# A change to a kernel

A Trainium2 kernel in raw Bass. Each change is traced through the code before it is run; then its result is given, and at the end why.

## The inputs

From the reference program:

~~~python
kernel_name = 'mk_xattn_seq_d2_seqx_r4_21ef65'
~~~

The reference program's inputs, by name, type and shape:

~~~text
x: float32 [4, 512, 320]
ctx_2048: float32 [4, 1024, 512]
fside_S_0: float32 [512]
L0_xattn_W_q: float32 [320, 320]
L0_xattn_W_k: float32 [512, 320]
L0_xattn_W_v: float32 [512, 320]
L0_xattn_W_k_ip: float32 [512, 320]
L0_xattn_W_v_ip: float32 [512, 320]
L0_xattn_W_out: float32 [320, 320]
L0_xattn_b_out: float32 [320]
L1_xattn_Wq: float32 [320, 320]
L1_xattn_Wk: float32 [320, 512]
L1_xattn_Wv: float32 [320, 512]
L1_xattn_Wk_ip: float32 [320, 512]
L1_xattn_Wv_ip: float32 [320, 512]
L1_xattn_Wo: float32 [320, 320]
L1_xattn_bo: float32 [320]
~~~

## The kernel

This version passes the check below. Parts that the changes do not touch are left out, as marked.

~~~python
import math
from collections import Counter, deque
from contextlib import ExitStack
import concourse.bass as bass
from concourse import mybir
ALU = mybir.AluOpType
ACT = mybir.ActivationFunctionType
F32 = mybir.dt.float32
F32R = mybir.dt.float32r
BF16 = mybir.dt.bfloat16
AX_X = mybir.AxisListType.X
P = 128
HEADS = 20
GROUP = 2
RING = 5
EPS = 1e-12
LOWEST = -3.0e38
SEM_SCALE = 0.5
LAG_UNITS = 124
WINDOW = 4
PRODUCTS = 6
IP, TEXT1 = 4, 77
KEY_EDGE = (IP, TEXT1)
Q_RUNS = ((0, 3, 0), (3, 5, 1), (5, 6, 2))
K_RUNS = ((0, 3), (3, 5), (5, 6))
VH = 22
VCOLS = 2 * VH
SEG = 256
V_SLOTS = 2
V1 = 33
CTX_COL = 17
SUM_COL = (16, 32)
P_SLOTS = 4
E_SLOTS = 3
SPACING = 2
BACKLOG = 5
MAX_SPAN = {"lead": (8, 4), "woven": (12, 9), "tail": (8, 14)}
ROWS_BEHIND = {"lead": 1, "woven": 3, "tail": 6}
BATCHES, PARTS = 4, 2
B, SQ, D, E, T = BATCHES * PARTS, 512 // PARTS, 320, 512, 1024
DH = D // HEADS
SCALE = float(DH) ** -0.5
NM = -(-D // P)
NE = E // P
NT = T // P
ST = SQ // P
HS = HEADS * ST
NG = HEADS // GROUP
MW = [min(P, D - P * m) for m in range(NM)]
UNITS = [(layer, b) for layer in range(2) for b in range(B)]
UNIT_KEYS = 2
NU = NT // UNIT_KEYS
LAST = 2 * B - 1
BLOCKS = [(P * m // DH, (P * m + MW[m]) // DH) for m in range(NM)]
PER_GROUP = GROUP * NU
def unit_sequence():
    groups, number, units = [], {}, []
    total = B * NG * PER_GROUP
    def add(layer, i):
        k, r = divmod(i, PER_GROUP)
        x = (layer * B + k // NG, k % NG)
        if x not in number:
            number[x] = len(groups)
            groups.append(x)
        units.append((number[x], x[0], x[1] * GROUP + r // NU, r % NU))
    for i in range(total + LAG_UNITS):
        if i < total:
            add(0, i)
        if i >= LAG_UNITS:
            add(1, i - LAG_UNITS)
    return groups, units
class Pause:
    def __init__(self, count):
        self.count = count
class Order:
    def __init__(self):
        self.steps, self.count, self.nth = [], Counter(), {}
        self.job, self.bank, self.bank_turn, self.before = {}, {}, {}, {}
        self.banks = deque(["spare", "score1", "av0", "acc0", "acc1", "acc2", "acc3"])
        self.latest_job = dict.fromkeys(self.banks, -1)
        self.note = {}
    def add(self, *step):
        self.steps.append(step)
        self.nth[step] = self.count[step[0]]
        self.count[step[0]] += 1
    def open_job(self, *key):
        self.banks.rotate(-1)
        bank = self.banks[0]
        self.job[key] = len(self.job)
        self.bank[key] = bank
        self.before[key] = self.latest_job[bank]
        self.latest_job[bank] = self.job[key]
        return self.job[key]
def plan():
    o = Order()
    seq, chunks = unit_sequence()
# ... lines 97 to 99 left out
    for n, (g, _, _, _) in enumerate(chunks):
# ... lines 101 to 104 left out
    tail = upper[-1] + 1
# ... lines 106 to 108 left out
    def window_of(n):
        return max(w for w, at in enumerate(windows) if at <= n)
    def phase(n):
        return "lead" if n < woven else "woven" if n < tail else "tail"
    now = [0]
    later, urgent, topq, bgq, current = deque(), deque(), deque(), deque(), []
    done = dict(part=[0, 0], splits=0, vst=0, xout=[0] * NM, ctx=-1, x_in=-1, wo=-1, w=-1)
    pieces, slot_no = deque(), [0]
    def put_off(*steps):
        for step in steps:
            pieces.append((slot_no[0] + 2, step))
    def drain():
        while pieces:
            o.add(*pieces.popleft()[1])
    def settle():
        while later:
            later.popleft()[1]()
# ... lines 126 to 130 left out
        def first():
            o.add("split_hi", u, m, key, i)
        later.append((now[0] + 1, first))
        def lower():
            o.add("lower", u, m, key, i)
            done["part"][i % 2] += 1
            o.note[{"edge": "k"}.get(key[0], key[0]) + "_split", u, m] = tuple(done["part"])
        later.append((now[0] + (2 if phase(now[0]) == "lead" else 3), lower))
    def project_q(u):
        def w_loads():
            o.add("wq_loads", u)
        def w_split():
            o.note["wq_split", u] = done["x_in"]
            o.add("wq_split", u)
            put_off(*[("wq_split_lo", u, i) for i in range(2)])
        def x_loads():
            o.note["x_loads", u] = tuple(done["xout"])
            o.add("x_loads", u)
        def x_split():
            o.note["x_split", u] = done["x_in"]
            o.add("x_split", u)
            put_off(*[("x_split_lo", u, i) for i in range(2)])
        def q_task(m):
            def go():
                drain()
                job = o.open_job("q", u, m)
                for k in range(NM):
                    o.add("q", u, m, k)
                    if k < NM - 1:
                        yield
                done["x_in"] = job
                split(u, m, ("q", u, m))
            return go
        q = [(NM, q_task(m)) for m in range(NM)]
        if UNITS[u][0] == 0:
            return [w_loads, x_loads, Pause(1), w_split, x_split, Pause(1)] + q
        first, second = close(u - B)
        return [w_loads] + first + [w_split] + second + [lambda: None, x_split, Pause(1)] + q
    def project_kv(u):
        layer = UNITS[u][0]
        def loads():
            o.note["kv_loads", u] = max(done["w"], done["ctx"])
            o.add("kv_loads", u)
            if u == B:
                o.add("edge_loads", u)
        tasks = [loads, Pause(3)]
        def k_task(m, half):
            def go():
                job = o.open_job("k", u, m, half)
                for k in range(NE):
                    o.add("k", u, m, half, k)
                    if k < NE - 1:
                        yield
                done["w"] = done["ctx"] = job
                split(u, m, ("k", u, m, half))
            return go
        def edge_task(m):
            def go():
                job = o.open_job("edge", u, m)
                for k in range(NE):
                    o.add("edge", u, m, k)
                    if k < NE - 1:
                        yield
                done["w"] = done["ctx"] = job
                split(u, m, ("edge", u, m))
            return go
# ... lines 197 to 199 left out
        def ip_squares():
            o.add("ip_squares", u)
        def ip_norm():
            o.open_job("ip_norm", u)
            o.add("ip_norm", u)
        def ip_values():
            done["w"] = done["ctx"] = o.open_job("ip_values", u)
            o.add("ip_values", u)
        def ip_scale():
            o.note["ip_scale", u] = done["w"]
            o.add("ip_scale", u)
        def v_loads():
            o.note["v_loads", u] = done["w"]
            o.add("v_loads", u)
# ... lines 214 to 217 left out
            def go():
                job = o.open_job("v", u, blk)
                for k in range(NE):
                    if k == NE - 1:
                        drain()
                    o.add("v", u, blk, k)
                    if k < NE - 1:
                        yield
                put_off(("v_hi", u, blk), ("v_rest", u, blk), *([("v_first", blk)] if u == 0 else []))
                done["w"] = done["ctx"] = job
                done["vst"] += 1
                o.note["v_done", u] = done["vst"]
# ... lines 230 to 232 left out
    def load_qk(g):
        o.add("load_qk", g)
    def load_v(g):
        drain()
        o.add("load_v", g)
    def maxima(g):
        def half_task(j, st, half):
            def go():
                o.open_job("max", g, j, st, half)
                o.add("max", g, j, st, half)
            return go
        def rows_task():
            if ("neg_parts", g) not in o.nth:
                settle()
            o.open_job("max_rows", g)
            o.add("max_rows", g)
            rows_done.add(g)
        def neg_task():
            o.add("neg", g)
            if g < 1:
                o.add("neg_parts", g)
                rows_task()
            else:
                later.append((now[0] + 1, lambda: o.add("neg_parts", g)))
                urgent.append((min(now[0] + ROWS_BEHIND[phase(start_of[g])], max(now[0] + 1, start_of[g] - 5)), rows_task))
        return [half_task(j, st, half) for j in range(GROUP) for st in range(ST) for half in range(2)] + [neg_task]
    def close(u):
        layer, b = UNITS[u]
        def fuse():
            drain()
            o.add("fuse_root", u)
        def fuse_exp(i):
            def go():
                o.add("fuse_exp", u, i)
            return go
        def fuse_probs(i):
            def go():
                o.add("fuse_probs", u, i)
            return go
        def idle():
            pass
        fusing = [fuse, idle] + [fuse_exp(i) for i in range(4)] + [idle] + [fuse_probs(i) for i in range(3)]
        def probs_rows():
            o.open_job("probs_rows", u)
            o.add("probs_rows", u)
        def w_loads():
            o.add("wo_loads", u)
        def w_split():
            drain()
            o.note["wo_split", u] = done["wo"]
            o.add("wo_split", u)
            put_off(*[("wo_split_lo", u, i) for i in range(2)])
# ... lines 285 to 287 left out
        def turn(m):
            def go():
                o.open_job("turn", u, m)
                steps = ST + 1 if layer == 0 else 1
                for k in range(steps):
                    o.add("turn", u, m, k)
                    if k < steps - 1:
                        yield
            return go
        def residual(m):
            o.add("residual", u, m)
        tasks += [lambda m=m: residual(m) for m in range(NM)]
        tasks += [(ST + 1 if layer == 0 else 1, turn(m)) for m in range(NM)]
        def finish(m):
            def go():
                drain()
                job = o.open_job("finish", u, m)
                for k in range(NM):
                    o.add("finish", u, m, k)
                    if k < NM - 1:
                        yield
                done["wo"] = job
                done["xout"][m] += 1
            return go
# ... lines 312 to 329 left out
    def run_all(*tasks):
        bgq.extend(tasks)
        while topq or bgq or current:
            run_step()
    def steps_of(tasks):
        return sum(t[0] if isinstance(t, tuple) else 1 for t in tasks if not isinstance(t, Pause))
# ... lines 336 to 342 left out
        layer = UNITS[u][0]
# ... lines 344 to 350 left out
    def due_of(u):
        return window_of(loads_from[place[(u, 0)]]) - (u < 2 * B - 1)
    def turn_head(u, h):
        if h == 0:
            drain()
        o.open_job("turn_head", u, h)
        o.add("turn_head", u, h)
# ... lines 358 to 394 left out
    def add_job(tasks, deadline, side="q"):
        jobs.append([deadline, deque(tasks), side, 0])
    blocks_seen = []
    def last_block(m):
        if ("finish", LAST - 1, NM - 1, NM - 1) not in o.nth:
            urgent.append((now[0] + 4, lambda: last_block(m)))
            return
        put_off(*[("combine_block", LAST, m, i) for i in range(4)])
        blocks_seen.append(m)
        if blocks_seen != list(range(m + 1)):
            raise RuntimeError(blocks_seen)
        if m < NM - 1:
            urgent.append((now[0] + 7, lambda: last_turn(m)))
        if m == 0:
            o.add("wo_loads", LAST)
    def last_turn(m):
        drain()
        o.open_job("turn", LAST, m)
        o.add("turn", LAST, m, 0)
        if m == 0:
            close(LAST)[1][0]()
        if m == NM - 2:
            for x in range(NM):
                o.add("residual", LAST, x)
    def last_close():
        o.open_job("turn", LAST, NM - 1)
        for m in range(NM):
            o.open_job("finish", LAST, m)
        for m in range(NM):
            for k in range(NM - 1):
                o.add("finish", LAST, m, k)
        drain()
        o.add("turn", LAST, NM - 1, 0)
        for m in range(NM):
            o.add("finish", LAST, m, NM - 1)
    def unit_done(u):
        layer, b = UNITS[u]
        if u == LAST:
            last_block(NM - 1)
            return
        put_off(*[("combine", u, i) for i in range(3 if layer == 0 else 7)])
        if layer == 0:
            add_job(project_q(B + b), due_of(B + b))
            if b + 2 < B:
                add_job(project_q(b + 2), due_of(b + 2))
            if b % PARTS == 1 and b + 3 < B:
                add_job(project_kv(b + 3), due_of(b + 3), "kv")
            if b % PARTS == 0 and b + 2 < B:
                add_job(project_kv(B + b + 2), due_of(B + b + 2), "kv")
        else:
            first, second = close(u)
            if u < LAST - 1:
                add_job(first + second, window_of(start_of[place[(u, 0)]] + 16 * PER_GROUP * NG // PER_GROUP))
            else:
                add_job(first + second, window_of(start_of[place[(LAST, 0)]] + 24))
    def last_group(deadline, tasks):
        return deadline - sum(t.count for t in tasks if isinstance(t, Pause))
# ... lines 452 to 454 left out
        for d, tasks, _, ready in sorted(jobs, key=lambda x: x[0]):
# ... lines 456 to 500 left out
    def score_to(n):
        while scored[0] < min(n, len(chunks) - 1):
            scored[0] += 1
            g = chunks[scored[0]][0]
            while g not in rows_done:
                if not (current or topq or bgq or urgent and urgent[0][0] <= now[0]):
                    forced.append((now[0], g))
                    urgent[0] = (now[0], urgent[0][1])
                run_step()
            o.add("score", scored[0])
    def low_to(n):
        while lowered[0] < min(n, scored[0]):
            lowered[0] += 1
            o.add("low", lowered[0])
    def rows_of(n):
        _, u, h, c = chunks[n]
        if n < 0 or UNITS[u][0] == 0 or c < NU - 1:
            return
        o.add("l1_rows", n)
        urgent.append((n + 3, lambda: turn_head(u, h)))
        if u == LAST and h + 1 in [end for _, end in BLOCKS[:-1]]:
            urgent.append((n + 5, lambda: last_block([end for _, end in BLOCKS].index(h + 1))))
        if h == HEADS - 1:
            urgent.append((n + 3, lambda: unit_done(u)))
    def hook(limit):
        while later and later[0][0] <= now[0]:
            later.popleft()[1]()
        slot_no[0] += 1
        if pieces and pieces[0][0] <= slot_no[0]:
            o.add(*pieces.popleft()[1])
        for _ in range(limit):
            if not current:
                due = bool(urgent and urgent[0][0] <= now[0])
                if not due and not topq and not bgq:
                    return
                if slot_no[0] < bank_ended.get(o.banks[-1], -SPACING) + SPACING and len(topq) + len(bgq) + due < BACKLOG:
                    return
            jobs_so_far = len(o.job)
            run_step()
            if not current and jobs_so_far:
                bank_ended[o.banks[0]] = slot_no[0]
# ... lines 542 to 567 left out
        layer, b = UNITS[u]
# ... lines 569 to 645 left out
    run_all(*[t for job in jobs for t in job[1] if not isinstance(t, Pause)])
    last_close()
    settle()
    drain()
    return o, seq, chunks, tail
def cross_attention_pair(nc, a, out):
    o, seq, chunks, tail = plan()
    nth, job, bank_of, before, note = o.nth, o.job, o.bank, o.before, o.note
    layer_of = [UNITS[u][0] for _, u, _, _ in chunks]
    on_pool = [layer_of[n] == 1 and (n < tail or n % 8 != 4) for n in range(len(chunks))]
    low_nth, seen = [], [0, 0]
    for n in range(len(chunks)):
        seen[on_pool[n]] += 1
        low_nth.append(seen[on_pool[n]])
    heads0, heads1 = [0], [0]
    for n in range(len(chunks)):
        ends = chunks[n][3] == NU - 1
        heads0.append(heads0[-1] + (ends and layer_of[n] == 0))
        heads1.append(heads1[-1] + (ends and layer_of[n] == 1))
    group_nth = [sum(1 for x in range(g) if x % RING == g % RING) + 1 for g in range(len(seq))]
    qk_ready = [16 * 3 * x for x in group_nth]
    score_name = ["score0" if n < tail + 3 or (n - tail) % 2 else "acc1" for n in range(len(chunks))]
# ... lines 668 to 682 left out
    with ctx:
        def sb(name, shape, dt=F32):
            return ctx.enter_context(nc.sbuf_tensor(name, shape, dt))
        def psum(name):
            return ctx.enter_context(nc.psum_tensor(name, [P, 512], F32))
        def sem(name):
            return ctx.enter_context(nc.semaphore(name))
        def scratch(name, shape, dt):
            return nc.dram_tensor(name, shape, dt, kind="Internal").ap()
# ... lines 692 to 719 left out
        prob = sb("prob", [P, E_SLOTS, 512])
# ... lines 721 to 724 left out
        MR = GROUP * ST
# ... lines 726 to 731 left out
        heads_out = [sb(f"heads_out{l}", [P, ST, HEADS, n]) for l, n in enumerate((VH, 2 * DH + 2))]
# ... lines 733 to 749 left out
        attn = sb("attn", [P, ST, HEADS, DH])
        w4 = sb("w4", [P, HS * IP])
        small = sb("small", [P, 6, HS])
        FUSED, TURNED = HS * IP, NM * SQ
# ... lines 754 to 756 left out
        acc_all = ctx.enter_context(nc.psum_tensor("acc", [P, 4, 512], F32))
# ... lines 758 to 788 left out
        s_main = sem("products_done")
        s_acc = sem("mix_in_psum")
        s_bg = sem("job_in_psum")
        s_exp = sem("prob_exp_done")
# ... lines 793 to 797 left out
        s_free = sem("job_out_of_psum")
        s_rows = sem("rows_out_of_psum_into_ring")
        s_low = [sem("prob_lo_dve"), sem("prob_lo_pool")]
# ... lines 801 to 813 left out
        s_comb = sem("combine_steps")
# ... lines 815 to 819 left out
        s_first_v = sem("first_values_copied")
        x_nth = {s[1]: i for i, s in enumerate([s for s in o.steps if s[0] == "x_split"])}
        unit_nth = {s[1]: i for i, s in enumerate([s for s in o.steps if s[0] == "x_loads"])}
        wq_nth = {s[1]: i for i, s in enumerate([s for s in o.steps if s[0] == "wq_loads"])}
        wo_nth = {s[1]: i for i, s in enumerate([s for s in o.steps if s[0] == "wo_loads"])}
        turn_nth = {s[1:3]: i for i, s in enumerate([s for s in o.steps if s[0] == "turn" and s[3] == (ST if UNITS[s[1]][0] == 0 else 0)])}
        kv_unit_nth = {s[1]: i for i, s in enumerate([s for s in o.steps if s[0] == "kv_loads"])}
        split_i = {s[3]: s[4] for s in o.steps if s[0] == "split"}
        close0 = {s[1]: i for i, s in enumerate([s for s in o.steps if s[0] == "fuse_root"])}
        comb_base, comb_here, base = {}, {}, 0
        for s in o.steps:
            if s[0] in ("turn_head", "values"):
                comb_here[s] = base
            if s[0] == "combine":
                comb_base.setdefault(s[1], base)
                base += 2 if s[2] == 0 else 1
            elif s[0] == "combine_block":
                comb_base.setdefault(s[1], base)
                base += 2 if s[3] == 0 else 1
        ip_nth = {s[1]: i for i, s in enumerate([s for s in o.steps if s[0] == "ip_norm"])}
        head_end = {(u, h): n for n, (g, u, h, c) in enumerate(chunks) if c == NU - 1}
        tok_last = {(UNITS[u][1] // PARTS, UNIT_KEYS * r + k): n for n, (g, u, h, r) in enumerate(chunks)
                    if UNITS[u][0] == 0 and UNITS[u][1] % PARTS == PARTS - 1 and h == HEADS - 1 for k in range(UNIT_KEYS)}
        v_nth = {key: i for i, key in enumerate([key for key in job if key[0] == "v"])}
        vc_nth = {key: i for i, key in enumerate([key for key in v_nth if UNITS[key[1]][0] == 0])}
        close_nth, x_split_done, splits_seen = {}, {}, 0
        out_side_free, side_job = {}, [None, None]
        for s in o.steps:
            kind = s[0]
# ... lines 849 to 866 left out
        def columns_of(key):
            if key[0] == "q":
                return 0, SQ
            layer = UNITS[key[1]][0]
            if key[0] == "edge":
                return 0, B // PARTS * KEY_EDGE[layer]
            return (TEXT1 if layer and key[3] == 0 else 0), (512 - IP if layer == 0 and key[3] else 512)
# ... lines 874 to 885 left out
        def v_weights(u):
            return (first_v_text, first_v_ip) if u == 0 else (w_text, w_ip)
        def kv_unit(u):
            return u - UNITS[u][1] % PARTS
        def batch_of(u):
            return UNITS[u][1] // PARTS
        def queries_of(u):
            at = SQ * (UNITS[u][1] % PARTS)
            return slice(at, at + SQ)
        COMBINED = (4, 8)
        LOW_SPLITS = {"wq_split_lo": "wq_split", "x_split_lo": "x_split", "wo_split_lo": "wo_split"}
        SPLITS = {"wq_split": ("wq", w_q_raw, w_q, wq_nth), "x_split": ("x", x_raw, x_in, x_nth), "wo_split": ("wo", w_o_raw, w_o, wo_nth)}
        LOADED = {"wq": s_wq, "x": s_x, "wo": s_wo}
        def rows_of_chunks(x):
            return [x[:, 0:NM - 1, :], x[0:MW[NM - 1], NM - 1, :]]
        def ring_of(g):
            return g % RING
# ... lines 903 to 915 left out
        def bc(v, n):
            return v.rearrange("p (x o) -> p x o", o=1).broadcast_to([P, v.shape[1], n])
        block = ctx.enter_context(nc.Block())
        @block.tensor
        def _(e):
            def bank_free(*key):
                name = bank_of[key]
                if before[key] >= 0:
                    e.wait_ge(*out_of_psum[before[key]])
                if name in ("acc2", "acc3") and heads_passed:
                    e.wait_ge(s_sq, ST * heads_passed)
                return bank[name]
            heads_passed = 0
            for s in o.steps:
# ... lines 930 to 947 left out
                elif kind == "mix":
# ... lines 949 to 980 left out
                    if s2 == 0 and k == 0:
                        e.wait_ge(s_low[0], low_nth[n])
                    v_one = VH if side == 0 else 0
                    e.matmul(out_a[:, v_one:v_one + SEG + VH], p_lo, tok_v[0:kk, c, seg, v_lo + v_one:v_lo + v_one + SEG + VH], start=False, stop=False)
# ... lines 985 to 988 left out
                    if k == 1 and s2 == 1:
                        mm.then_inc(s_main, 1)
                    elif last:
                        mm.then_inc(s_acc, 1)
                elif kind == "av1":
                    n = s[1]
# ... lines 995 to 998 left out
                    for k in range(UNIT_KEYS):
# ... lines 1000 to 1003 left out
                        queries.append(slice(k * SQ, (k + 1) * SQ))
                    e.wait_ge(s_exp, n + 1)
                    if r == 0:
                        e.wait_ge(s_v[slot], 32 * (v_turn[g] // V_SLOTS + 1))
                        if out_before[u, h]:
                            e.wait_ge(s_out, rows_out["l1_rows", head_end[out_before[u, h]]])
                        elif out_name[u, h] == "av0":
                            e.wait_ge(*out_of_psum[note["head", n]["av0"]])
                        else:
                            e.wait_ge(s_sq, ST * heads_passed - 1)
                    for k in range(UNIT_KEYS):
                        e.matmul(both[0:n_out[k], 0:SQ], weights[k], prob_hi[:, ps, queries[k]],
                                 start=r == 0 and k == 0, stop=False, skip_group_check=r > 0 or k > 0)
                    e.wait_ge(s_low[on_pool[n]], low_nth[n])
                    for k in range(UNIT_KEYS):
                        mm = e.matmul(both[0:n_out[k], 0:SQ], weights[k], prob_lo[:, ps, queries[k]], start=False,
                                      stop=r == 0 and k == 0 or r == NU - 1 and k == 1, skip_group_check=r > 0 or k > 0)
                    mm.then_inc(s_main, 1)
                elif kind == "max":
                    _, g, j, st, half = s
# ... lines 1024 to 1029 left out
                elif kind == "max_rows":
# ... lines 1031 to 1037 left out
                    for r in range(MR):
                        mm = e.matmul(bg[0:n_rows, r * P:(r + 1) * P], row_parts[:, layer, r, 0:n_rows], ident_bf[:], start=True, stop=True)
                    mm.then_inc(s_bg, 1)
                elif kind == "q":
                    _, u, m, k = s
# ... lines 1043 to 1098 left out
                elif kind == "v":
# ... lines 1100 to 1115 left out
                    if k == NE - 1:
                        mm.then_inc(s_bg, 1)
                elif kind == "turn_head":
                    _, u, h = s
# ... lines 1120 to 1122 left out
                    for st in range(ST):
                        mm = e.transpose(bg[:, st * P:st * P + w], out_rows[0:w, side, st * P:(st + 1) * P], ident[0:w, 0:w])
                    mm.then_inc(s_bg, 1)
                elif kind == "probs_rows":
                    u = s[1]
                    e.wait_ge(s_fp, 4 * close0[u] + 4)
                    bg = bank_free(*s)
                    for st in range(ST):
                        mm = e.transpose(bg[0:HEADS * IP, st * P:(st + 1) * P], fused[:, st * HEADS * IP:(st + 1) * HEADS * IP], ident[:])
                    mm.then_inc(s_bg, 1)
                elif kind == "turn":
                    _, u, m, k = s
                    layer, b = UNITS[u]
                    w = MW[m]
                    key = ("turn", u, m)
                    if k == 0:
                        e.wait_ge(s_comb, comb_base[u] + (5 * (m + 1) if u == LAST else COMBINED[layer]))
                        if layer == 0:
                            e.wait_ge(*out_of_psum[job["probs_rows", u]])
                        bank_free(*key)
                    bg = bank[bank_of[key]]
                    fl = [attn[:, st, :, :].rearrange("p h d -> p (h d)")[:, P * m:P * m + w] for st in range(ST)]
                    if layer == 1:
                        for st in range(ST):
                            mm = e.transpose(bg[0:w, st * P:(st + 1) * P], fl[st], ident[:])
                        mm.then_inc(s_bg, 1)
                    elif k == 0:
                        e.matmul(bg[0:w, 0:SQ], v_block[:, batch_of(u) % 2, P * m:P * m + w], probs_t, start=True, stop=True)
                    else:
                        st = k - 1
                        mm = e.matmul(bg[0:w, st * P:(st + 1) * P], fl[st], ident[:], start=False, stop=True, skip_group_check=True)
                        if st == ST - 1:
                            mm.then_inc(s_bg, 1)
                elif kind == "finish":
                    _, u, m, k = s
# ... lines 1158 to 1168 left out
                    if k == NM - 1:
                        mm.then_inc(s_bg, 1)
                if kind == "mix" and s[2] == 1 and s[3] == 1 and chunks[s[1]][3] == NU - 1:
                    heads_passed += 1
        @block.scalar
        def _(e):
            sq_count = 0
            for s in o.steps:
                kind = s[0]
                if kind == "score":
                    n = s[1]
                    ps, es = n % P_SLOTS, n % E_SLOTS
                    bank_s = score[n]
                    e.wait_ge(s_score, n + 1)
                    if n >= E_SLOTS:
                        m = n - E_SLOTS
                        e.wait_ge(s_low[on_pool[m]], low_nth[m])
                    e.activation(prob[:, es, :], bank_s[:, :], ACT.Exp, scale=SCALE)
                    if n >= P_SLOTS:
                        e.wait_ge(s_main, n - P_SLOTS + 1)
                    e.activation(prob_hi[:, ps, :], bank_s[:, :], ACT.Exp, scale=SCALE).then_inc(s_exp, 1)
                elif kind == "mix":
                    n, s2, k = s[1:]
                    g, u, h, r = chunks[n]
                    if r == NU - 1 and k == 1:
                        t0 = VCOLS * (1 - h % GROUP)
                        if s2 == 0:
                            e.wait_ge(s_acc, sq_count // 2 + 1)
                        else:
                            e.wait_ge(s_main, n + 1)
                        at = 0 if h % GROUP == 0 else SEG
                        if sq_count >= 4:
                            e.wait_ge(s_values, sq_count - 3)
                        e.activation(val_raw[:, sq_count % 4, :], acc[2 * s2 + v_turn[g] % 2][:, at:at + VCOLS], ACT.Copy).then_inc(s_copied, 1)
                        if sq_count:
                            e.wait_ge(s_sq, sq_count)
# ... lines 1205 to 1259 left out
                elif kind == "fuse_probs" and s[2] == 0:
                    e.wait_ge(s_fx, 9 * close0[s[1]] + 9)
                    e.activation(fused, fused, ACT.Exp).then_inc(s_f_exp, 1)
        @block.vector
        def _(e):
            for s in o.steps:
# ... lines 1266 to 1276 left out
                    e.memset(v_stage.bitcast(F32)[:], 0.0).then_inc(s_mem, 1)
                    e.memset(row_parts[:], 0.0).then_inc(s_mem, 1)
                    e.memset(max_parts[:, 1, :, :, 1], LOWEST).then_inc(s_mem, 1)
                elif kind == "constant_parts":
                    e.wait_ge(s_const, 64)
                    e.tensor_scalar(text_rows[:], ip_rows[:], -1.0, 1.0, ALU.mult, ALU.add).then_inc(s_mem, 1)
                    e.tensor_copy(ident_bf[:], ident[:]).then_inc(s_mem, 1)
                elif kind == "low":
                    n = s[1]
                    if not on_pool[n]:
                        ps, es = n % P_SLOTS, n % E_SLOTS
                        e.wait_ge(s_exp, n + 1)
                        e.tensor_tensor(prob_lo[:, ps, :], prob[:, es, :], prob_hi.bitcast(F32)[:, ps, :],
                                        ALU.subtract).then_inc(s_low[0], 1)
                elif kind == "split":
                    _, u, m, key, i = s
                    w, (lo, hi) = MW[m], columns_of(key)
                    f = part_f[0:w, i % 2, lo:hi]
                    e.wait_ge(s_bg, job[key] + 1)
# ... lines 1296 to 1308 left out
                elif kind == "ip_squares":
                    u = s[1]
                    ip_cols = ctx_t[:, :, T - IP:T]
                    for i in range(2):
                        e.wait_ge(s_ctx[i], 16 * (kv_unit_nth[u] + 1))
                    e.tensor_tensor(ip_sq[:], ip_cols, ip_cols, ALU.mult).then_inc(s_ipsq, 1)
                    e.tensor_copy(ip_rep[:], ip_cols.rearrange("p c (o n) -> p c o n", o=1).broadcast_to([P, NE, HEADS, IP])).then_inc(s_iprep, 1)
                elif kind == "ip_norm":
# ... lines 1317 to 1441 left out
                elif kind == "turn_head":
# ... lines 1443 to 1449 left out
                    e.tensor_reduce(ho[:, :, h, 0:2 * DH].rearrange("p s (w d) -> p s w d", w=2),
                                    both[:, :, :, 0:2 * DH].rearrange("p s w (k d) -> p s w d k", k=2), AX_X, ALU.add)
                    e.tensor_copy(ho[:, :, h, SUM_COL[1]:SUM_COL[1] + 2], both[:, :, :, 2 * DH]).then_inc(s_free, 1)
                elif kind == "combine":
                    _, u, piece = s
# ... lines 1455 to 1462 left out
                    if piece == 0 and layer == 0:
                        e.wait_ge(s_values, ST * heads0[head_end[u, HEADS - 1] + 1])
                        e.reciprocal(rs, ho[:, :, SUM_COL[0]]).then_inc(s_comb, 1)
                        e.tensor_copy(w4.rearrange("p (x n) -> p x n", n=IP), ho[:, :, CTX_COL:CTX_COL + IP]).then_inc(s_comb, 1)
                    elif piece == 0:
                        e.wait_ge(*out_of_psum[job["turn_head", u, HEADS - 1]])
                        e.reciprocal(rs, ho[:, :, SUM_COL[1]]).then_inc(s_comb, 1)
                        e.reciprocal(rs2, ho[:, :, SUM_COL[1] + 1]).then_inc(s_comb, 1)
                    elif piece <= ST:
                        e.wait_ge(s_comb, i0 + 1)
                        e.tensor_tensor(at, ho[:, half, 0:DH], bc(rs[:, half], DH), ALU.mult).then_inc(s_comb, 1)
                    elif piece <= 2 * ST:
                        e.wait_ge(s_comb, i0 + 2)
                        e.tensor_tensor(image, image, bc(rs2[:, half], DH), ALU.mult).then_inc(s_comb, 1)
                    else:
                        e.wait_ge(s_comb, i0 + 2 * ST + 1 + st + 1)
                        e.tensor_tensor(at, at, image, ALU.add).then_inc(s_comb, 1)
                elif kind == "combine_block":
                    _, u, m, piece = s
                    h0, h1 = BLOCKS[m]
                    i0 = comb_base[u] + 5 * m
                    ho = heads_out[1][:, :, h0:h1, :]
                    at, image = attn[:, :, h0:h1, :], ho[:, :, :, DH:2 * DH]
                    sums = [small[:, i, :].rearrange("p (s h) -> p s h", s=ST)[:, :, h0:h1] for i in (1, 2)]
                    wide = [x.rearrange("p s (h o) -> p s h o", o=1).broadcast_to([P, ST, h1 - h0, DH]) for x in sums]
                    if piece == 0:
                        e.wait_ge(*out_of_psum[job["turn_head", u, h1 - 1]])
                        for i in range(2):
                            e.reciprocal(sums[i], ho[:, :, :, SUM_COL[1] + i]).then_inc(s_comb, 1)
                    elif piece == 1:
                        e.wait_ge(s_comb, i0 + 1)
                        e.tensor_tensor(at, ho[:, :, :, 0:DH], wide[0], ALU.mult).then_inc(s_comb, 1)
                    elif piece == 2:
                        e.wait_ge(s_comb, i0 + 2)
                        e.tensor_tensor(image, image, wide[1], ALU.mult).then_inc(s_comb, 1)
                    else:
                        e.wait_ge(s_comb, i0 + 4)
                        e.tensor_tensor(at, at, image, ALU.add).then_inc(s_comb, 1)
                elif kind == "fuse_exp":
                    _, u, piece = s
                    par = u % 2
                    i0 = 9 * close0[u]
                    rs, nrm, n2 = small[:, 0, :], small[:, 3, :], small[:, 4, :]
                    fu, w4v = fused.rearrange("p (x n) -> p x n", n=IP), w4.rearrange("p (x n) -> p x n", n=IP)
                    if piece == 0:
                        e.wait_ge(s_f_root, close0[u] + 1)
                        e.wait_ge(s_comb, comb_base[u] + 2)
                        e.tensor_tensor(nrm, nrm, rs, ALU.mult).then_inc(s_fx, 1)
                        e.wait_ge(s_fx, i0 + 1)
                        e.tensor_scalar(nrm, nrm, EPS, None, ALU.max).then_inc(s_fx, 1)
                        e.wait_ge(s_fx, i0 + 2)
                        e.reciprocal(n2, nrm).then_inc(s_fx, 1)
                    elif piece == 1:
                        e.wait_ge(s_fx, i0 + 3)
                        e.tensor_tensor(n2, n2, rs, ALU.mult).then_inc(s_fx, 1)
                        e.wait_ge(s_fx, i0 + 4)
                        e.tensor_tensor(w4v, w4v, bc(n2, IP), ALU.mult).then_inc(s_fx, 1)
                    elif piece == 2:
                        e.wait_ge(s_fx, i0 + 5)
                        e.tensor_scalar(w4v, w4v, SEM_SCALE, None, ALU.mult).then_inc(s_fx, 1)
                        e.wait_ge(s_fx, i0 + 6)
                        e.scalar_tensor_tensor(fu, ip_scores[:, par, :, :, :].rearrange("p s h n -> p (s h) n"), SCALE, w4v,
                                               ALU.mult, ALU.add).then_inc(s_fx, 1)
                    else:
                        e.wait_ge(s_fx, i0 + 7)
                        e.tensor_reduce(nrm, fu, AX_X, ALU.max).then_inc(s_fx, 1)
                        e.wait_ge(s_fx, i0 + 8)
                        e.tensor_tensor(fu, fu, bc(nrm, IP), ALU.subtract).then_inc(s_fx, 1)
                elif kind == "fuse_probs":
# ... lines 1532 to 1541 left out
                    elif piece == 2:
# ... lines 1543 to 1545 left out
                        e.wait_ge(s_fp, i0 + 3)
                        e.tensor_tensor(fu, fu, bc(n2, IP), ALU.mult).then_inc(s_fp, 1)
                elif kind == "probs_rows":
                    e.wait_ge(s_bg, job[s] + 1)
                    e.tensor_copy(probs_t, bank[bank_of[s]][0:HEADS * IP, 0:SQ]).then_inc(s_free, 1)
                elif kind in LOW_SPLITS:
                    _, u, i = s
# ... lines 1553 to 1571 left out
                        e.wait_ge(s_bias, 16 * 2 * NM)
                    e.scalar_tensor_tensor(x_res[0:w, m, :], bank[bank_of[key]][0:w, 0:SQ], bias[0:w, layer, m:m + 1], x_res[0:w, m, :],
                                           ALU.add, ALU.add).then_inc(s_free, 1)
        @block.gpsimd
        def _(e):
            for s in o.steps:
                kind = s[0]
                if kind == "low":
                    n = s[1]
                    if on_pool[n]:
                        ps, es = n % P_SLOTS, n % E_SLOTS
                        e.wait_ge(s_exp, n + 1)
                        e.tensor_tensor(prob_lo[:, ps, :], prob[:, es, :], prob_hi.bitcast(F32)[:, ps, :],
                                        ALU.subtract).then_inc(s_low[1], 1)
                elif kind == "split_hi":
                    _, u, m, key, i = s
                    w, (lo, hi) = MW[m], columns_of(key)
                    e.wait_ge(s_h0, i + 1)
                    e.tensor_tensor(part_r[0:w, i % 2, lo:hi], part_f[0:w, i % 2, lo:hi], part_bf[0:w, i % 2, 0, lo:hi],
# ... lines 1591 to 1597 left out
                elif kind == "v_hi":
# ... lines 1599 to 1603 left out
                    if UNITS[u][0] == 1:
                        e.tensor_tensor(st[:, :, DH:2 * DH], v_f[0:w, i % 2, 0:D].rearrange("p (h d) -> p h d", d=DH),
                                        stf[:, :, 0:DH], ALU.subtract).then_inc(s_v3, 1)
                    else:
                        e.tensor_tensor(v_pairs[:, i % 2, :, 0:4:3, 0:DH], v_f[:, i % 2, 0:D].rearrange("p (x j d) -> p x j d", j=2, d=DH),
                                        v_pairs.bitcast(F32)[:, i % 2, :, 1:3, 0:DH], ALU.subtract).then_inc(s_v3, 1)
                elif kind == "tokens":
                    _, b, c = s
# ... lines 1612 to 1616 left out
        def _(e):
            for s in o.steps:
# ... lines 1619 to 1710 left out
                elif kind == "load_qk":
# ... lines 1712 to 1726 left out
                    e.dma_start(q_ring[0:96, slot, :, :],
                                q_scr[u, at, :, :].rearrange("(h d) i t -> (d i) h t", d=DH)).then_inc(s_qk[slot], 16)
                elif kind == "load_v":
                    g = s[1]
# ... lines 1731 to 1735 left out
                    if g in v_free:
                        e.wait_ge(s_main, v_free[g])
                    for j in range(GROUP):
                        c0 = (h0 + j) * VCOLS
# ... lines 1740 to 1751 left out
                    e.dma_start(tok_stage[:, c % 2, :], a["ctx"][b, c * P:(c + 1) * P, :]).then_inc(s_tok[c % 2], 16)
                elif kind == "load_bias":
                    for layer in range(2):
                        for m in range(NM):
                            e.dma_start(bias[0:MW[m], layer, m:m + 1], a[f"b{layer}"][P * m:P * m + MW[m], :]).then_inc(s_bias, 16)
                elif kind == "residual":
                    _, u, m = s
                    layer, b = UNITS[u]
                    w, nth_close = MW[m], close_nth[u]
                    e.wait_ge(s_comb, comb_base[u] + (5 if u == LAST else COMBINED[layer]))
                    if nth_close:
                        e.wait_ge(s_xout[m], 16 * nth_close)
                        e.wait_ge(s_lo["x"], 2 * x_split_done[s])
                    src = a["xT"][batch_of(u)][:, queries_of(u)] if layer == 0 else x1_scr[b]
                    e.dma_start(x_res[0:w, m, :], src[P * m:P * m + w, :]).then_inc(s_res[m], 16)
                elif kind == "finish" and s[3] == NM - 1:
                    _, u, m, _ = s
                    layer, b = UNITS[u]
                    w = MW[m]
# ... lines 1771 to 1780 left out
def kernel(**inputs):
# ... lines 1782 to 1786 left out
    B, S, D = x.shape
    T = c.shape[1]
# ... lines 1789 to 1809 left out
    aps = {k: nc.dram_tensor(f"in_{k}", v.shape, F32, kind="ExternalInput").ap() for k, v in arrays.items()}
    out = nc.dram_tensor("out_T", (B, D, S), F32, kind="ExternalOutput").ap()
# ... lines 1812 to 1815 left out
~~~

## The check

Each version is built for the chip and then run in the instruction-level simulator with its race detector on. The run must end, and the outputs must be finite and agree with the reference within bounds. A version can fail by a data race, a semaphore race, a deadlock, NaN or inf, wrong values, a read of memory that it has not written, or a refusal by the build. The simulator fills memory that was never written with NaN and refuses most reads of bytes that still belong to an earlier tile.

## Change 1, to the kernel above

~~~diff
--- before.py
+++ after.py
@@ -51,6 +51,8 @@
 UNIT_KEYS = 2
 NU = NT // UNIT_KEYS
 LAST = 2 * B - 1
+BY_BLOCKS = (LAST - 1, LAST)
+WHOLE_EVERY = 3
 BLOCKS = [(P * m // DH, (P * m + MW[m]) // DH) for m in range(NM)]
 PER_GROUP = GROUP * NU
 def unit_sequence():
@@ -432,7 +434,10 @@
         if u == LAST:
             last_block(NM - 1)
             return
-        put_off(*[("combine", u, i) for i in range(3 if layer == 0 else 7)])
+        if u in BY_BLOCKS:
+            put_off(*[("combine_block", u, NM - 1, i) for i in range(3)], *[("combine_sum", u, st) for st in range(ST)])
+        else:
+            put_off(*[("combine", u, i) for i in range(3 if layer == 0 else 7)])
         if layer == 0:
             add_job(project_q(B + b), due_of(B + b))
             if b + 2 < B:
@@ -518,8 +523,12 @@
             return
         o.add("l1_rows", n)
         urgent.append((n + 3, lambda: turn_head(u, h)))
-        if u == LAST and h + 1 in [end for _, end in BLOCKS[:-1]]:
-            urgent.append((n + 5, lambda: last_block([end for _, end in BLOCKS].index(h + 1))))
+        if u in BY_BLOCKS and h + 1 in [end for _, end in BLOCKS[:-1]]:
+            m = [end for _, end in BLOCKS].index(h + 1)
+            if u == LAST:
+                urgent.append((n + 5, lambda: last_block(m)))
+            else:
+                urgent.append((n + 5, lambda: put_off(*[("combine_block", u, m, i) for i in range(3)])))
         if h == HEADS - 1:
             urgent.append((n + 3, lambda: unit_done(u)))
     def hook(limit):
@@ -652,10 +661,11 @@
     o, seq, chunks, tail = plan()
     nth, job, bank_of, before, note = o.nth, o.job, o.bank, o.before, o.note
     layer_of = [UNITS[u][0] for _, u, _, _ in chunks]
-    on_pool = [layer_of[n] == 1 and (n < tail or n % 8 != 4) for n in range(len(chunks))]
+    on_pool = [layer_of[n] == 1 for n in range(len(chunks))]
+    whole = [n >= tail and (n - tail) % WHOLE_EVERY == 1 for n in range(len(chunks))]
     low_nth, seen = [], [0, 0]
     for n in range(len(chunks)):
-        seen[on_pool[n]] += 1
+        seen[on_pool[n]] += not whole[n]
         low_nth.append(seen[on_pool[n]])
     heads0, heads1 = [0], [0]
     for n in range(len(chunks)):
@@ -826,7 +836,7 @@
         kv_unit_nth = {s[1]: i for i, s in enumerate([s for s in o.steps if s[0] == "kv_loads"])}
         split_i = {s[3]: s[4] for s in o.steps if s[0] == "split"}
         close0 = {s[1]: i for i, s in enumerate([s for s in o.steps if s[0] == "fuse_root"])}
-        comb_base, comb_here, base = {}, {}, 0
+        comb_base, comb_done, comb_here, base = {}, {}, {}, 0
         for s in o.steps:
             if s[0] in ("turn_head", "values"):
                 comb_here[s] = base
@@ -834,8 +844,12 @@
                 comb_base.setdefault(s[1], base)
                 base += 2 if s[2] == 0 else 1
             elif s[0] == "combine_block":
-                comb_base.setdefault(s[1], base)
+                comb_base.setdefault(s[1:3], base)
                 base += 2 if s[3] == 0 else 1
+                comb_done[s[1:3]] = base
+            elif s[0] == "combine_sum":
+                base += 1
+                comb_done[s[1], NM - 1] = base
         ip_nth = {s[1]: i for i, s in enumerate([s for s in o.steps if s[0] == "ip_norm"])}
         head_end = {(u, h): n for n, (g, u, h, c) in enumerate(chunks) if c == NU - 1}
         tok_last = {(UNITS[u][1] // PARTS, UNIT_KEYS * r + k): n for n, (g, u, h, r) in enumerate(chunks)
@@ -1011,6 +1025,13 @@
                             e.wait_ge(*out_of_psum[note["head", n]["av0"]])
                         else:
                             e.wait_ge(s_sq, ST * heads_passed - 1)
+                    if whole[n]:
+                        for k in range(UNIT_KEYS):
+                            mm = e.matmul(both[0:n_out[k], 0:SQ], weights[k].bitcast(F32), prob[:, n % E_SLOTS, queries[k]],
+                                          start=r == 0 and k == 0, stop=r == 0 and k == 0 or r == NU - 1 and k == 1,
+                                          skip_group_check=r > 0 or k > 0)
+                        mm.then_inc(s_main, 1)
+                        continue
                     for k in range(UNIT_KEYS):
                         e.matmul(both[0:n_out[k], 0:SQ], weights[k], prob_hi[:, ps, queries[k]],
                                  start=r == 0 and k == 0, stop=False, skip_group_check=r > 0 or k > 0)
@@ -1136,7 +1157,7 @@
                     w = MW[m]
                     key = ("turn", u, m)
                     if k == 0:
-                        e.wait_ge(s_comb, comb_base[u] + (5 * (m + 1) if u == LAST else COMBINED[layer]))
+                        e.wait_ge(s_comb, comb_done[u, m if u == LAST else NM - 1] if u in BY_BLOCKS else comb_base[u] + COMBINED[layer])
                         if layer == 0:
                             e.wait_ge(*out_of_psum[job["probs_rows", u]])
                         bank_free(*key)
@@ -1182,7 +1203,13 @@
                     e.wait_ge(s_score, n + 1)
                     if n >= E_SLOTS:
                         m = n - E_SLOTS
-                        e.wait_ge(s_low[on_pool[m]], low_nth[m])
+                        if whole[m]:
+                            e.wait_ge(s_main, m + 1)
+                        else:
+                            e.wait_ge(s_low[on_pool[m]], low_nth[m])
+                    if whole[n]:
+                        e.activation(prob[:, es, :], bank_s[:, :], ACT.Exp, scale=SCALE).then_inc(s_exp, 1)
+                        continue
                     e.activation(prob[:, es, :], bank_s[:, :], ACT.Exp, scale=SCALE)
                     if n >= P_SLOTS:
                         e.wait_ge(s_main, n - P_SLOTS + 1)
@@ -1283,7 +1310,7 @@
                     e.tensor_copy(ident_bf[:], ident[:]).then_inc(s_mem, 1)
                 elif kind == "low":
                     n = s[1]
-                    if not on_pool[n]:
+                    if not on_pool[n] and not whole[n]:
                         ps, es = n % P_SLOTS, n % E_SLOTS
                         e.wait_ge(s_exp, n + 1)
                         e.tensor_tensor(prob_lo[:, ps, :], prob[:, es, :], prob_hi.bitcast(F32)[:, ps, :],
@@ -1480,7 +1507,7 @@
                 elif kind == "combine_block":
                     _, u, m, piece = s
                     h0, h1 = BLOCKS[m]
-                    i0 = comb_base[u] + 5 * m
+                    i0 = comb_base[u, m]
                     ho = heads_out[1][:, :, h0:h1, :]
                     at, image = attn[:, :, h0:h1, :], ho[:, :, :, DH:2 * DH]
                     sums = [small[:, i, :].rearrange("p (s h) -> p s h", s=ST)[:, :, h0:h1] for i in (1, 2)]
@@ -1491,13 +1518,19 @@
                             e.reciprocal(sums[i], ho[:, :, :, SUM_COL[1] + i]).then_inc(s_comb, 1)
                     elif piece == 1:
                         e.wait_ge(s_comb, i0 + 1)
-                        e.tensor_tensor(at, ho[:, :, :, 0:DH], wide[0], ALU.mult).then_inc(s_comb, 1)
+                        text = ho[:, :, :, 0:DH]
+                        e.tensor_tensor(at if u == LAST else text, text, wide[0], ALU.mult).then_inc(s_comb, 1)
                     elif piece == 2:
                         e.wait_ge(s_comb, i0 + 2)
                         e.tensor_tensor(image, image, wide[1], ALU.mult).then_inc(s_comb, 1)
                     else:
                         e.wait_ge(s_comb, i0 + 4)
                         e.tensor_tensor(at, at, image, ALU.add).then_inc(s_comb, 1)
+                elif kind == "combine_sum":
+                    _, u, st = s
+                    ho = heads_out[1][:, st, :, :]
+                    e.wait_ge(s_comb, comb_base[u, NM - 1] + 4)
+                    e.tensor_tensor(attn[:, st, :, :], ho[:, :, 0:DH], ho[:, :, DH:2 * DH], ALU.add).then_inc(s_comb, 1)
                 elif kind == "fuse_exp":
                     _, u, piece = s
                     par = u % 2
@@ -1578,7 +1611,7 @@
                 kind = s[0]
                 if kind == "low":
                     n = s[1]
-                    if on_pool[n]:
+                    if on_pool[n] and not whole[n]:
                         ps, es = n % P_SLOTS, n % E_SLOTS
                         e.wait_ge(s_exp, n + 1)
                         e.tensor_tensor(prob_lo[:, ps, :], prob[:, es, :], prob_hi.bitcast(F32)[:, ps, :],
@@ -1758,7 +1791,7 @@
                     _, u, m = s
                     layer, b = UNITS[u]
                     w, nth_close = MW[m], close_nth[u]
-                    e.wait_ge(s_comb, comb_base[u] + (5 if u == LAST else COMBINED[layer]))
+                    e.wait_ge(s_comb, comb_done[u, 0 if u == LAST else NM - 1] if u in BY_BLOCKS else comb_base[u] + COMBINED[layer])
                     if nth_close:
                         e.wait_ge(s_xout[m], 16 * nth_close)
                         e.wait_ge(s_lo["x"], 2 * x_split_done[s])
~~~

### Trace

1. The hunks, in order:
 - Constants `BY_BLOCKS` = (14, 15), since B = 8 and `LAST` = 15, and `WHOLE_EVERY` = 3.
 - `unit_done`: unit 14 gets three `combine_block` pieces for block 2, then two `combine_sum` steps.
 - `rows_of`: unit 14 gets blocks 0 and 1 early.
 - `on_pool` becomes all of layer 1; `whole` is new; `low_nth` skips whole chunks.
 - `comb_base` is keyed (u, m) for block units; `comb_done` is new.
 - TensorE `av1`: a whole chunk multiplies `prob` in fp32 and skips `prob_hi` and `prob_lo`.
 - TensorE `turn` and the `residual` load: new `s_comb` targets.
 - ScalarE `score`: one activation for a whole chunk, and a `s_main` wait where the slot's last owner was whole.
 - VectorE and GpSimd `low`: skip whole chunks.
 - `combine_block` and `combine_sum`: in-place text product, then the sum into `attn`.

2. Low counters. `seen[on_pool[n]] += not whole[n]` counts exactly the chunks that run a `low`. In the tail the chunks t, t+2, t+3, t+5 increment `s_low[1]`, while t+1 and t+4 do not. If t has count c, then t+1 stores c, t+2 stores c+1 and t+3 stores c+2. The non-whole waiters ask for their own number. The `mix` path reads `s_low[0]`, and layer 0 chunks are all off pool and never whole, because `whole` needs n >= `tail`. The VectorE share of the tail (n % 8 == 4) moves to GpSimd with its counter, and one engine per counter remains. This closes.

3. Is the fp32 `prob` slot safe? ScalarE writes `prob[:, n % 3]`. Take n = t+4, m = t+1 (whole): the reader is TensorE, and the wait is `s_main >= m+1`. `s_main` rises once per chunk: by `mm.then_inc(s_main, 1)` in `av1`, by the k == 1, s2 == 1 product in `mix`, and by the new branch before `continue`. The last increment sits on the last matmul, and matmuls complete in order, so m+1 means chunk m has been read. For n = t+5, m = t+2, the reader is the GpSimd `low`, and `s_low[1]` covers it. For n = t+1, m = t-2, whichever of the two `s_low` semaphores applies is chosen by `on_pool[m]`. No gap remains.

4. RAW on `prob` in TensorE: `e.wait_ge(s_exp, n + 1)` stands before the branch, and for a whole chunk the increment is attached to the activation that writes `prob`. ScalarE increments once in either path, so the numbering n+1 holds.

5. `prob_hi` and `prob_lo` have 4 slots. A whole chunk touches neither. Suppose n = t+5 is non-whole: its slot owner n-4 = t+1 was whole, so the last real user is t-3. ScalarE waits `s_main >= n-3`, which covers t+1 and, in TensorE order, t-3. The `low` of n waits `s_exp >= n+1`, behind that wait, so `prob_lo` is protected too.

6. Can the tighter wait lock? Exp n now needs product n-3 when n-3 is whole; before it needed only n-4. A cycle needs TensorE to wait on exp n, or on work that stands behind or depends on it, before issuing product n-3. In the tail the score banks alternate between `score0` and `acc1`, so score n+2 is the first score that would need exp n. That would require scoring five ahead of the products. The loop that sets the lookahead is left out. Non-whole exps already need product n-4, and three `prob` slots keep exps close to the lows. Nothing printed makes such a cycle, but this stays a residual risk.

7. The fp32 matmul's operands: `weights[k].bitcast(F32)` matches `prob` in F32, so both sides are fp32; the moving side is 256 columns and the output is fp32 PSUM, within one bank. The values in the ring keep the same bytes. `prob_hi + prob_lo` stands for `prob`, so one fp32 product gives the same sum as the two parts.

8. PSUM flags. At r = 0, k = 0: start is true and stop is true; k = 1 has start false with the group check skipped. The original also opened at k = 0 and closed on the low matmul with k = 0. At r = 3, k = 1 stop is true. A head mixing whole and non-whole chunks has one start at r = 0 and accumulates afterwards, since the Trainium skill's PSUM page says a matmul without `first_mm` adds where the bit is set. The `r == 0` bank waits stand before the branch.

9. Block numbering. `BLOCKS` = (0,8), (8,16), (16,20). For unit 14, block 0 at base x: piece 0 gives x+1, x+2, piece 1 x+3, piece 2 x+4. Block 1 starts at x+4 and block 2 at x+8; the two sums bring x+13, x+14. `pieces` is first in, first out, so no other combine splits a block. Waits: piece 1 asks x+1 (`sums[0]`), piece 2 x+2 (`sums[1]`), `combine_sum` asks `comb_base[14, 2] + 4` = x+12, after every product. `comb_done[14, 2]` = x+14 feeds `turn`. For unit 15, `comb_done[15, m]` equals the old base + 5(m+1), and `residual` gets the old +5.

10. Are the heads ready when a block starts? `turn_head` is queued at n+3, the block at n+5, and piece 0 waits `out_of_psum[job["turn_head", u, h1 - 1]]`. The lambda's `m` is local to one call of `rows_of`, so it is not rebound. Later heads write `ho` at h >= 8, apart from block 0's in-place products. Unit 15's first `turn_head` calls `drain()`, so the sums precede it in VectorE order, and `comb_here` counts them because `base += 1` is applied.

11. `attn` WAR against `turn` of unit 13 on TensorE. `combine_sum` has no such wait of its own. The early blocks write only `ho`, so `attn` is first touched after unit 14 ends, the same point at which the old `combine` wrote it. Between lie 80 chunks of unit 14, and the VectorE `finish` steps of unit 13, which come from jobs behind its turns, stand ahead in its stream. The left-out lines of `combine` might have held a wait; nothing printed shows one.

12. Remaining keys: `fuse_exp` uses `comb_base[u]` for layer 0 only, and `combine` runs only for units up to 13. Both still find plain keys. `combine_sum` operands are [128, 20, 16] SBUF views, legal on VectorE.

13. Weighing: no certain fault was found. The riskiest new access is the fp32 read of `prob` by TensorE, closed by `e.wait_ge(s_main, m + 1)`. What remains are the lookahead of step 6 and the `attn` reuse of step 11. The forecast is a pass.

Verdict before the run: it passes the check (chance of passing: 80 in 100).

### Result

The version passed the check. It also gave the right result on a Trainium2 chip.

## Why change 1 passed

A near version failed with a data race:

~~~text
RaceCondition: Single-core race (core 0)
READ(small) without proper synchronization with prior op WRITE(small) which is DVE instruction #5264, but this READ is only synchronized with DVE instructions through #5259.
Prior Instruction I-51319 : DVE Reciprocal wait:S[job_out_of_psum]>=1604 out=[dt.float32@small_set+48:[[240, 128], [20, 2], [1, 8]]] in=[dt.float32@heads_out1_set+304:[[1360, 128], [680, 2], [34, 8]]]  update:S[combine_steps]++1
[cut]
~~~

From that version to this one (the hunks that bear on the fault; 3 others are left out):

~~~diff
--- before.py
+++ after.py
@@ -845,6 +845,10 @@
                 base += 2 if s[2] == 0 else 1
             elif s[0] == "combine_block":
-                comb_base.setdefault(s[1], base)
+                comb_base.setdefault(s[1:3], base)
                 base += 2 if s[3] == 0 else 1
+                comb_done[s[1:3]] = base
+            elif s[0] == "combine_sum":
+                base += 1
+                comb_done[s[1], NM - 1] = base
         ip_nth = {s[1]: i for i, s in enumerate([s for s in o.steps if s[0] == "ip_norm"])}
         head_end = {(u, h): n for n, (g, u, h, c) in enumerate(chunks) if c == NU - 1}
@@ -1154,5 +1158,5 @@
                     key = ("turn", u, m)
                     if k == 0:
-                        e.wait_ge(s_comb, comb_base[u] + (5 * (m + 1) if u == LAST else 5 * NM if u in BY_BLOCKS else COMBINED[layer]))
+                        e.wait_ge(s_comb, comb_done[u, m if u == LAST else NM - 1] if u in BY_BLOCKS else comb_base[u] + COMBINED[layer])
                         if layer == 0:
                             e.wait_ge(*out_of_psum[job["probs_rows", u]])
@@ -1504,5 +1508,5 @@
                     _, u, m, piece = s
                     h0, h1 = BLOCKS[m]
-                    i0 = comb_base[u] + 5 * m
+                    i0 = comb_base[u, m]
                     ho = heads_out[1][:, :, h0:h1, :]
                     at, image = attn[:, :, h0:h1, :], ho[:, :, :, DH:2 * DH]
@@ -1515,5 +1519,6 @@
                     elif piece == 1:
                         e.wait_ge(s_comb, i0 + 1)
-                        e.tensor_tensor(at, ho[:, :, :, 0:DH], wide[0], ALU.mult).then_inc(s_comb, 1)
+                        text = ho[:, :, :, 0:DH]
+                        e.tensor_tensor(at if u == LAST else text, text, wide[0], ALU.mult).then_inc(s_comb, 1)
                     elif piece == 2:
                         e.wait_ge(s_comb, i0 + 2)
@@ -1522,4 +1527,9 @@
                         e.wait_ge(s_comb, i0 + 4)
                         e.tensor_tensor(at, at, image, ALU.add).then_inc(s_comb, 1)
+                elif kind == "combine_sum":
+                    _, u, st = s
+                    ho = heads_out[1][:, st, :, :]
+                    e.wait_ge(s_comb, comb_base[u, NM - 1] + 4)
+                    e.tensor_tensor(attn[:, st, :, :], ho[:, :, 0:DH], ho[:, :, DH:2 * DH], ALU.add).then_inc(s_comb, 1)
                 elif kind == "fuse_exp":
                     _, u, piece = s
@@ -1782,5 +1792,5 @@
                     layer, b = UNITS[u]
                     w, nth_close = MW[m], close_nth[u]
-                    e.wait_ge(s_comb, comb_base[u] + (5 if u == LAST else 5 * NM if u in BY_BLOCKS else COMBINED[layer]))
+                    e.wait_ge(s_comb, comb_done[u, 0 if u == LAST else NM - 1] if u in BY_BLOCKS else comb_base[u] + COMBINED[layer])
                     if nth_close:
                         e.wait_ge(s_xout[m], 16 * nth_close)
~~~

The easiest place to break is the numbering of `s_comb` for unit 14, whose blocks are now spread over the unit. Layer 0 runs until i = 639. Unit 14's head 7 ends at i = 635 and head 15 at i = 667, so unit 7's `combine`, 4 increments, most likely falls between block 0 and block 1. The code decides the case: every wait must count the increments actually issued before it.

The near version used `comb_base[u] + 5 * m`. With unit 14's first base x, block 1's piece 1 waited for x+6, while its first reciprocal made increment x+10 (5 + 4 + 1). The message fits. `small` offset 48 is 40 + 8 and `heads_out1` offset 304 is 8·34 + 32, both with 8 heads, which is block 1. The read was ordered only through #5259, before #5264.

Here `comb_base.setdefault(s[1:3], base)` and `i0 = comb_base[u, m]` take the base of each block. `comb_done` does the same for `turn` and `residual`, where the near `5 * NM` gave x+15 against a true end of x+19.

`attn` is also kept out of the early blocks: the text product stays in `ho` and `combine_sum` fills `attn` at the end. Otherwise unit 7's `combine` would likely overwrite block 0; no run isolates that.

The trace in hindsight. The forecast was right. Step 9 came nearest by following the block bases, but it missed the gap that matters. "Block 1 starts at x+4 and block 2 at x+8" is false: with unit 7's 4 increments between, they start at x+8 and x+12. "x+13, x+14" should be x+17, x+18; "x+12" for the `combine_sum` wait should be x+16; and "`comb_done[14, 2]` = x+14" should be x+18. The per-block keys absorb the shift. Step 11 looked at "`turn` of unit 13", while unit 7 likely uses `attn` later; it rested on left-out lines. Its "The early blocks write only `ho`" is also too narrow: piece 0 of each block writes its reciprocals into `small`, the tensor of the near version's race. The passing run settles the lookahead doubt of step 6 and the `attn` doubt of step 11 for this schedule.

To carry over. When one unit's steps on a shared counting semaphore are split into pieces issued at different times, check whether another unit's increments can fall between them, and whether each wait takes its base per piece rather than as a fixed offset from the first.
